# A change to a kernel

A Trainium2 kernel in raw Bass for eight cores. Each change is traced through the code before it is run; then its result is given, and at the end why.

## The inputs

From the reference program:

~~~python
kernel_name = 'mk_cond_resid_d1_seqx_r2_7c2c72'
_drawn_inputs = setup_inputs
def setup_inputs(seed: int=0):
    np.random.seed(seed)
    _w = jnp.asarray
    def _rec_inputs():
        import jax
        import jax.numpy as jnp
        _rk = jax.random.key(seed)
        x = 7.22e-05 + 1 * jax.random.normal(jax.random.fold_in(_rk, 1), (32, 512, 512), jnp.float32)
        _lenS = 512 - jax.random.randint(jax.random.fold_in(_rk, 7), (32,), 0, max(1, 512 // 4) + 1, jnp.int32)
        _lenS2 = 512 - jax.random.randint(jax.random.fold_in(_rk, 8), (32,), 0, max(1, 512 // 4) + 1, jnp.int32)
        cond_512 = 0.0061147 + 1.02565 * jax.random.normal(jax.random.fold_in(_rk, 11), (32, 256), jnp.float32)
        return (x, cond_512)
    x, cond_512 = _rec_inputs()
    def _L0_cond_setup():
        import jax, jax.numpy as jnp
        import numpy as np
        import math
        HEAD_NUM = 16
        EPS = 1e-08
        def modulated_linear(x, s, aff_w, aff_b, w, b):
            style = s @ aff_w.T + aff_b
            w_mod = w[None, :, :] * style[:, None, :]
            demod = jax.lax.rsqrt(jnp.sum(w_mod * w_mod, axis=2) + EPS)
            w_mod = w_mod * demod[:, :, None]
            return jnp.einsum('bni,boi->bno', x, w_mod) + b
        key = jax.random.key(seed)
        ks = jax.random.split(key, 6)
        B, N, F, S = (8, 512, 512, 256)
        return {'x': jax.random.normal(ks[0], (B, N, F), dtype=jnp.float32), 's': jax.random.normal(ks[1], (B, S), dtype=jnp.float32), 'k_aff_w': jax.random.normal(ks[2], (F, S), dtype=jnp.float32) * 0.02, 'k_aff_b': jnp.ones((F,), dtype=jnp.float32), 'k_w': jax.random.normal(ks[3], (F, F), dtype=jnp.float32) * 0.02, 'k_b': jnp.zeros((F,), dtype=jnp.float32), 'o_aff_w': jax.random.normal(ks[4], (F, S), dtype=jnp.float32) * 0.02, 'o_aff_b': jnp.ones((F,), dtype=jnp.float32), 'o_w': jax.random.normal(ks[5], (F, F), dtype=jnp.float32) * 0.02, 'o_b': jnp.zeros((F,), dtype=jnp.float32)}
    _L0_cond_all = _L0_cond_setup()
    _L0_cond_in = {k: v for k, v in _L0_cond_all.items() if k in ('k_aff_w', 'k_aff_b', 'k_w', 'k_b', 'o_aff_w', 'o_aff_b', 'o_w', 'o_b')}
    del _L0_cond_all
    return {'x': x, 'cond_512': cond_512, 'L0_cond_k_aff_w': _L0_cond_in['k_aff_w'], 'L0_cond_k_aff_b': _L0_cond_in['k_aff_b'], 'L0_cond_k_w': _L0_cond_in['k_w'], 'L0_cond_k_b': _L0_cond_in['k_b'], 'L0_cond_o_aff_w': _L0_cond_in['o_aff_w'], 'L0_cond_o_aff_b': _L0_cond_in['o_aff_b'], 'L0_cond_o_w': _L0_cond_in['o_w'], 'L0_cond_o_b': _L0_cond_in['o_b']}
def setup_inputs(seed=0):
    import zlib
    import numpy as np
    out = dict(_drawn_inputs(seed))
    spreads = {'L0_cond_k_aff_b': (1.0, 0.2),
     'L0_cond_k_b': (0.0, 0.1),
     'L0_cond_o_aff_b': (1.0, 0.2),
     'L0_cond_o_b': (0.0, 0.1)}
    factors = {}
    for name, (base, spread) in spreads.items():
        noise = np.random.default_rng([zlib.crc32(name.encode()), seed]).standard_normal(out[name].shape)
        drawn = base * np.exp(spread * noise) if base else spread * noise
        out[name] = jnp.asarray(drawn.astype(out[name].dtype))
    for name, factor in factors.items():
        out[name] = (out[name] * factor).astype(out[name].dtype)
    return out
~~~

## The kernel

This version passes the check below. Parts that the changes do not touch are left out, as marked.

~~~python
from contextlib import ExitStack
import concourse.bass as bass
from concourse import mybir
from concourse.alu_op_type import AluOpType as ALU
F32 = mybir.dt.float32
F32R = mybir.dt.float32r
ACT = mybir.ActivationFunctionType
AX_X = mybir.AxisListType.X
P = 128
CORES = 8
B = 32 // CORES
N, F, S = 512, 512, 256
H, D = 16, 32
C = F // P
SC = S // P
HC = H // C
G = N // P
Q = 4
QT = P // Q
PAIRS = QT // 2
OCT = QT // 8
BLK = 2 * H
NQ = B * Q
SCALE = float(D) ** -0.5
EPS = 1e-8
DMA = 16
AFF_BK, AFF_BO, BIAS_O, BIAS_KO = (C * n for n in range(4))
BIAS_K = 4 * C
COND = BIAS_K + H
PAIR_MASK = COND + SC * 32
PART = PAIR_MASK + 2
IDENT = PART + B
CONSTS = IDENT + P
HALF = P // 2
ITEMS = [("k", b, c, None) for b in range(B) for c in range(C)]
ITEMS += [("o", b, c, None) for b in range(B - 1) for c in range(C)]
ITEMS += [("o", B - 1, c, half) for half in range(2) for c in range(C)]
FIRST_O = B * C
LAST_O = FIRST_O + (B - 1) * C
ROUNDS = NQ // 2
FILLS = [[8, 9], [10, 11], [12, 13], [14, 15], [16, 17], [18, 19], [20, 21], [22, 23]]
AFTER = FILLS[-1][-1] + 1
SPLITS = {3: ("o", 0), 5: ("o", 1), 7: ("o", 2)}
HEADS = {0: [4, 5, 6, 7], 2: [8, 9], 3: [10, 11], 4: [12, 13], 5: [14, 15]}
BIASES = {3: 0, 4: 1, 6: 2}
AV_FIRST = (4, 6)
def in_other_bank(p):
    return 2 <= p < C or p >= AFTER and (p - AFTER) % 4 >= 2
def in_front(p):
    return max((o for o in range(p) if (in_other_bank(o), o % 2) == (in_other_bank(p), p % 2)), default=None)
def splits_in_front(kind, b):
    return b - 1 if kind == "k" else B - 1 + b
def place_of(c, hh):
    return C * hh + c
def build(nc, x, consts_in, turn_in, k_aff_t, k_w_t, o_aff_t, o_w_t, out):
    x_v = x.rearrange("b (c p) n -> b c p n", p=P)
    out_v = out.rearrange("b (c p) n -> b c p n", p=P)
    wk_v = k_w_t.rearrange("(c p) o -> c p o", p=P)
    with ExitStack() as ctx:
        def sb(name, shape, dtype=F32):
            return ctx.enter_context(nc.sbuf_tensor(name, shape, dtype))
        consts = sb("consts", [P, CONSTS])
        to_group = sb("to_group", [P, HC, P])
        wk = sb("wk", [P, 2, C, F], F32R)
        wo = sb("wo", [P, 2, C, F], F32R)
        style = sb("style", [P, 2, C, B])
        style_sq = sb("style_sq", [P, 2, C, 32])
        var_k = sb("var_k", [P, C, B])
        root_of_k = sb("root_of_k", [P, H, B])
        demod_k = sb("demod_k", [P, H, B])
        root_of_ko = sb("root_of_ko", [P, C, B])
        demod_ko = sb("demod_ko", [P, C, B])
        var_o = sb("var_o", [P, C, B])
        root_of_o = sb("root_of_o", [P, C, B])
        demod_o = sb("demod_o", [P, C, B])
        small = sb("small", [P, 1])
        xs = sb("xs", [P, B, C, N])
        split = sb("split", [P, 2, 2, C, N], F32R)
        ks = sb("ks", [P, G, C, P])
        kt_in = sb("kt_in", [P, H, P])
        kt = sb("kt", [P, P, H])
        kd = sb("kd", [P, G, 2 * PAIRS, BLK])
        vs = sb("vs", [P, Q * OCT, P])
        ex = sb("ex", [P, 2, 512])
        mx = sb("mx", [P, 2, 32])
        inv = sb("inv", [P, 2, 32])
        weights = sb("weights", [P, 2, 2, 512])
        pt = sb("pt", [P, 2, 2 * OCT * G // 2, P])
        ot = sb("ot", [P, 2, H, P])
        oc = sb("oc", [P, G, C, P])
        aff_o = sb("aff_o", [P, SC, F])
        rows_o = sb("rows_o", [P, F])
        prob, turned = weights[:, 0, :, :], weights[:, 1, :, :]
        wk_t = ks[:, :, :, :].rearrange("p g c t -> p g (c t)")
        wk_of = kt_in[:, :, :].rearrange("p h t -> p (h t)").rearrange("p (c f) -> p c f", c=C)
        wk_sq = ot[:, 0, :, :].rearrange("p h t -> p (h t)").rearrange("p (c f) -> p c f", c=C)
        wo_sq = ot[:, 1, :, :].rearrange("p h t -> p (h t)").rearrange("p (c f) -> p c f", c=C)
        wo_t = oc[:, :, :, :].rearrange("p g c t -> p g (c t)")
        aff_k = vs[:, :, :].rearrange("p u f -> p (u f)")[:, 0:SC * F].rearrange("p (k f) -> p k f", k=SC)
        ot_last = ot[:, (B - 1) % 2, :, :].rearrange("p h t -> p (h t)").rearrange("p (s h t) -> p s h t", s=2, h=H)
        oc_last = oc[:, :, :, :].rearrange("p g c t -> p (g c t)").rearrange("p (s g c t) -> p s g c t", s=2, g=G, c=C)
        ident = consts[:, IDENT:IDENT + P]
        cond = consts[:, COND:COND + SC * 32].rearrange("p (k b) -> p k b", k=SC)
        part = consts[:, PART:PART + B]
        pair_mask = consts[:, PAIR_MASK:PAIR_MASK + 2]
        names = """
            consts_loaded turn_loaded aff_o_loaded wo_loaded zeroed
            style_k_ps style_o_ps var_k_ps turned_k_ps var_o_ps wk_squared wo_squared wk_hi wk_lo wo_hi wo_lo
            padded parts_ps parts_out factors_k factors_ko factors_o root_k root_ko root_o split_hi split_lo proj_ps
            wk_act half_ps kt_act kt_dve oc_act proj_out kt_ready kd_landed s_ps v_ps
            max_ready shifted exp_ready sum_ready inv_ready inv_masked
            prob_ready turned pt_act pt_dve pt_pool vs_ready av_ps ot_ready x3_biased x_biased o_out stored""".split()
        s = {name: ctx.enter_context(nc.semaphore(name)) for name in names}
        def sems(name, count):
            return [ctx.enter_context(nc.semaphore(f"{name}{n}")) for n in range(count)]
        aff_k_loaded = sems("aff_k_loaded", 2)
        wk_loaded = sems("wk_loaded", C)
        x0_loaded = sems("x0_loaded", C)
        x_loaded = sems("x_loaded", B)
        kt_landed = sems("kt_landed", B)
        kt_pool = sems("kt_pool", B)
        oc_landed = sems("oc_landed", B + 1)
        oc_pool = sems("oc_pool", B + 1)
        def bank_pair(name):
            return ctx.enter_context(nc.psum_tensor(name, [P, 2, 512], F32))
        ps_p = bank_pair("ps_p")
        ps_s = bank_pair("ps_s")
        ps_v = bank_pair("ps_v")
        ps_a = bank_pair("ps_a")
        REGROUP = [(hh, g) for g in range(G) for hh in range(HC)]
        LAST_OF_SP = [REGROUP[0::3], REGROUP[0::2]]
        LAST_OF_ACT = REGROUP[1::3]
        LAST_OF_POOL = [REGROUP[2::3], REGROUP[1::2]]
        def by_group(tile):
            return tile.rearrange("p (g t) -> p g t", g=G)
        def half_of(tile, half):
            return by_group(tile)[:, :, HALF * half:HALF * half + HALF]
        def k_rows(b):
            return oc if b == 2 else ks
        OF_POOL = REGROUP[4::2]
        OF_SP = [hg for hg in REGROUP if hg not in OF_POOL]
        K_SP, K_POOL = REGROUP[0::2], REGROUP[1::2]
        def kt_dma(eng, b, hh, g):
            dst = kt_in[32 * g:32 * g + 32, C * hh:C * hh + C, :]
            return eng.dma_start(dst, k_rows(b)[32 * hh:32 * hh + 32, g, :, :])
        def kd_dma(eng, r, g):
            rows, k = slice(32 * g, 32 * g + 32), 2 * r % Q
            return eng.dma_start(kd[rows, g, :, :].rearrange("p n f -> p (n f)"),
                                 kt[rows, QT * k:QT * k + 2 * QT, :].rearrange("p t h -> p (t h)"))
        def oc_dma(eng, b, hh, g):
            return eng.dma_start(oc[32 * hh:32 * hh + 32, g, :, :], ot[32 * g:32 * g + 32, b % 2, HC * hh:HC * hh + HC, :])
        def oc_last_dma(eng, half, hh, g):
            return eng.dma_start(oc_last[32 * hh:32 * hh + 32, half, g, :, :],
                                 ot_last[32 * g:32 * g + 32, half, HC * hh:HC * hh + HC, :])
        def operand(kind, b, i, half):
            if kind == "k":
                return xs[:, b, i, :]
            return oc[:, :, i, :] if half is None else oc_last[:, half, :, i, :]
        def bank_of(p):
            return (ps_a if in_other_bank(p) else ps_p)[:, p % 2, :]
        def late_bank(p):
            return (ps_v if p < 2 else ps_s)[:, p % 2, :]
        block = ctx.enter_context(nc.Block())
        @block.sync
        def _(sp):
            def load():
                affine = k_aff_t.rearrange("(k p) i -> p k i", p=P)
                sp.dma_start(aff_k[:, :, 0:F // 2], affine[:, :, 0:F // 2]).then_inc(aff_k_loaded[0], DMA)
                sp.dma_start(consts[:, :], consts_in).then_inc(s["consts_loaded"], DMA)
                for c in range(2):
                    sp.dma_start(wk_t[:, c, :], wk_v[c]).then_inc(wk_loaded[c], DMA)
                    sp.dma_start(xs[:, 0, c, :], x_v[0, c]).then_inc(x0_loaded[c], DMA)
                sp.dma_start(aff_k[:, :, F // 2:F], affine[:, :, F // 2:F]).then_inc(aff_k_loaded[1], DMA)
                for c in range(2, C):
                    sp.dma_start(wk_t[:, c, :], wk_v[c]).then_inc(wk_loaded[c], DMA)
                for c in range(2, C):
                    sp.dma_start(xs[:, 0, c, :], x_v[0, c]).then_inc(x0_loaded[c], DMA)
                sp.dma_start(to_group[:, :, :], turn_in).then_inc(s["turn_loaded"], DMA)
                sp.dma_start(xs[:, 1, :, :], x_v[1].rearrange("c p n -> p c n")).then_inc(x_loaded[1], DMA)
                sp.dma_start(wo_t[:, :, :], o_w_t.rearrange("(c p) o -> p c o", p=P)).then_inc(s["wo_loaded"], DMA)
                sp.dma_start(aff_o[:, :, :], o_aff_t.rearrange("(k p) i -> p k i", p=P)).then_inc(s["aff_o_loaded"], DMA)
            def load_x(b):
                sp.dma_start(xs[:, b, :, :], x_v[b].rearrange("c p n -> p c n")).then_inc(x_loaded[b], DMA)
            def regroup_k(b, part):
                sp.wait_ge(s["proj_out"], C * b)
                if b > 1:
                    sp.wait_ge(s["kt_ready"], Q * (b - 1))
                for hh, g in K_SP[4 * part:4 * part + 4]:
                    kt_dma(sp, b, hh, g).then_inc(kt_landed[b], DMA)
            def diagonal(r):
                if r < 2:
                    sp.wait_ge(s["kt_dve"], C)
                else:
                    sp.wait_ge(s["kt_ready"], 2 * r - 2)
                if r == 0:
                    sp.wait_ge(s["zeroed"], 1)
                else:
                    sp.wait_ge(s["s_ps"], r)
                for g in range(G):
                    kd_dma(sp, r, g).then_inc(s["kd_landed"], DMA)
            def regroup_out(b, part):
                sp.wait_ge(s["ot_ready"], Q * b + Q)
                if b == 0:
                    sp.wait_ge(kt_landed[2], len(K_SP) * DMA)
                    sp.wait_ge(kt_pool[2], len(K_POOL) * DMA)
                else:
                    sp.wait_ge(s["split_lo"], C * (B - 1 + b))
                for hh, g in OF_SP[part]:
                    oc_dma(sp, b, hh, g).then_inc(oc_landed[b], DMA)
            def regroup_last(half):
                sp.wait_ge(s["ot_ready"], NQ - 2 + 2 * half)
                if half == 0:
                    sp.wait_ge(s["split_lo"], C * (2 * B - 2))
                for hh, g in LAST_OF_SP[half]:
                    oc_last_dma(sp, half, hh, g).then_inc(oc_landed[B - 1 + half], DMA)
            def store(b, c):
                done = C * b + c + 1 if b < B - 1 else C * B + c + 1
                sp.wait_ge(s["o_out"], done)
                sp.dma_start(out_v[b, c], xs[:, b, c, :]).then_inc(s["stored"], DMA)
            load()
            sp.wait_ge(s["proj_ps"], C)
            load_x(2)
            diagonal(0)
            load_x(3)
            diagonal(1)
            for part in range(2):
                regroup_k(1, part)
            diagonal(2)
            regroup_k(2, 0)
            diagonal(3)
            regroup_k(2, 1)
            regroup_out(0, slice(0, 4))
            diagonal(4)
            regroup_out(0, slice(4, 10))
            diagonal(5)
            for part in range(2):
                regroup_k(3, part)
            regroup_out(1, slice(0, 5))
            diagonal(6)
            regroup_out(1, slice(5, 10))
            diagonal(7)
            for c in range(C):
                store(0, c)
            regroup_out(2, slice(0, 10))
            for c in range(2):
                store(1, c)
            regroup_last(0)
            regroup_last(1)
            for c in range(2, C):
                store(1, c)
            for b in range(2, B):
                for c in range(C):
                    store(b, c)
            sp.wait_ge(s["stored"], B * C * DMA)
        @block.tensor
        def _(pe):
            def warm_up(bank, count):
                pe.wait_ge(s["padded"], 2)
                zeros = ex[:, 0, 0:2 * P]
                for _ in range(count):
                    nc.tensor.matmul(bank[:, 0:2 * P], zeros[:, 0:P], zeros, start=True, stop=True)
            def style_k(bank, half):
                if half == 0:
                    pe.wait_ge(s["consts_loaded"], DMA)
                pe.wait_ge(aff_k_loaded[half], DMA)
                for c in range(2 * half, 2 * half + 2):
                    for k in range(SC):
                        last = nc.tensor.matmul(bank[:, B * c:B * c + B], aff_k[:, k, P * c:P * c + P],
                                                cond[:, k, 0:B], start=(k == 0), stop=(k == SC - 1))
                last.then_inc(s["style_k_ps"], 1)
            def style_o(bank):
                pe.wait_ge(s["kt_act"], C)
                pe.wait_ge(s["aff_o_loaded"], DMA)
                for c in range(C):
                    for k in range(SC):
                        last = nc.tensor.matmul(bank[:, B * c:B * c + B], aff_o[:, k, P * c:P * c + P],
                                                cond[:, k, 0:B], start=(k == 0), stop=(k == SC - 1))
                last.then_inc(s["style_o_ps"], 1)
            def partial_rows(bank, chunks, columns, rows):
                for k in range(chunks):
                    last = nc.tensor.matmul(bank[32 * k:32 * k + 32, :], columns[:, k, :], rows[:, k, :],
                                            start=True, stop=True)
                last.then_inc(s["parts_ps"], 1)
            def sum_parts(n, chunks, rows, bank, done):
                pe.wait_ge(s["parts_out"], n)
                used = slice(0, 32 * chunks)
                for c in range(C):
                    last = nc.tensor.matmul(bank[:, B * c:B * c + B], rows[used, P * c:P * c + P], part[used, :],
                                            start=True, stop=True)
                last.then_inc(s[done], 1)
            def turn_variance(bank):
                pe.wait_ge(s["turn_loaded"], DMA)
                pe.wait_ge(s["factors_k"], 5)
                for hh in range(HC):
                    last = nc.tensor.matmul(bank[:, C * B * hh:C * B * hh + C * B], to_group[:, hh, :],
                                            var_k[:, :, :].rearrange("p c b -> p (c b)"), start=True, stop=True)
                last.then_inc(s["turned_k_ps"], 1)
            def bank_free(p):
                o = in_front(p)
                if p in (AFTER + 2, AFTER + 3):
                    pe.wait_ge(s["ot_ready"], NQ - 2 + p % 2 + 1)
                elif o < C:
                    pe.wait_ge(s["kt_act"], o + 1)
                elif o < FIRST_O:
                    pe.wait_ge(s["proj_out"], o - C + 1)
                else:
                    pe.wait_ge(s["o_out"], o - FIRST_O + 1)
            def first_keys(p, half):
                bank = bank_of(p) if half == 0 else late_bank(p)
                for hh in range(HC):
                    for i in range(2 * half, 2 * half + 2):
                        if p == 0 and hh == 0:
                            pe.wait_ge(s["wk_act"], i + 1)
                            pe.wait_ge(x0_loaded[i], DMA)
                        for g in range(G):
                            last = nc.tensor.matmul(bank[32 * g:32 * g + 32, P * hh:P * hh + P],
                                                    wk_of[:, i, P * p + D * hh:P * p + D * hh + D],
                                                    xs[:, 0, i, P * g:P * g + P], start=(i % 2 == 0), stop=(i % 2 == 1))
                last.then_inc(s["half_ps" if half == 0 else "proj_ps"], 1)
            def projection(p):
                kind, b, c, half = ITEMS[p]
                w, w_lo = (wk, s["wk_lo"]) if kind == "k" else (wo, s["wo_lo"])
                n = splits_in_front(kind, b)
                bank = bank_of(p)
                if half is not None:
                    bank = bank[:, 0:G * HALF]
                operands = C * n + (C if half else 0)
                bank_free(p)
                for i in range(C):
                    if c == 0:
                        pe.wait_ge(s["split_lo"], operands + i + 1)
                        if n in (0, B - 1):
                            pe.wait_ge(w_lo, i + 1)
                    for a, d in ((0, 0), (0, 1), (1, 0)):
                        moving = split[:, n % 2, d, i, :]
                        if half is not None:
                            moving = half_of(moving, half)
                        last = nc.tensor.matmul(bank, w[:, a, i, P * c:P * c + P], moving,
                                                start=(i == 0 and a == d), stop=(i == C - 1 and a == 1))
                last.then_inc(s["proj_ps"], 1)
            def scores(r):
                pe.wait_ge(s["kd_landed"], (r + 1) * G * DMA)
                if r > 0:
                    pe.wait_ge(s["shifted"], 2 * r)
                for q in (2 * r, 2 * r + 1):
                    for u in range(OCT):
                        for pair in range(4):
                            tok = QT * (q % Q) + 8 * u + 2 * pair
                            column = 64 * (OCT * (q % 2) + u)
                            for half in range(2):
                                rows = slice(64 * half, 64 * half + 64)
                                last = nc.tensor.matmul(
                                    ps_s[32 * pair:32 * pair + 32, half, column:column + 64],
                                    kt[rows, tok:tok + 2, :].rearrange("p t h -> p (t h)"),
                                    kd[rows, 2 * half:2 * half + 2, PAIRS * (q % 2) + 4 * u + pair, :],
                                    start=True, stop=True)
                last.then_inc(s["s_ps"], 1)
            def values(q):
                k = q % Q
                if q >= 2:
                    pe.wait_ge(s["vs_ready"], q - 1)
                for u in range(OCT):
                    tok = QT * k + 8 * u
                    last = nc.tensor.transpose(ps_v[:, q % 2, P * u:P * u + P],
                                               kt[:, tok:tok + 8, :].rearrange("p t h -> p (t h)"), ident)
                last.then_inc(s["v_ps"], 1)
            def attention(r):
                pe.wait_ge(s["vs_ready"], 2 * r + 2)
                pe.wait_ge(s["pt_act"], 2 * r + 2)
                pe.wait_ge(s["pt_dve"], 2 * r + 2)
                pe.wait_ge(s["pt_pool"], 2 * r + 2)
                if r > 0:
                    pe.wait_ge(s["ot_ready"], 2 * r)
                elif r == 0:
                    pe.wait_ge(s["factors_o"], 3)
                for q in (2 * r, 2 * r + 1):
                    for u in range(OCT):
                        n = OCT * (q % 2) + u
                        for g in range(G):
                            for half in range(2):
                                rows = slice(64 * half, 64 * half + 64)
                                last = nc.tensor.matmul(
                                    ps_a[32 * g:32 * g + 32, half, 64 * n:64 * n + 64],
                                    vs[rows, OCT * (q % Q) + u, 32 * g:32 * g + 32],
                                    pt[rows, g // 2, 2 * n + g % 2, 64 * half:64 * half + 64],
                                    start=True, stop=True)
                last.then_inc(s["av_ps"], 1)
            warm_up(ps_s[:, 1, :], 4)
            style_k(ps_v[:, 0, :], 0)
            warm_up(ps_s[:, 1, :], 9)
            first_keys(0, 0)
            style_k(ps_v[:, 0, :], 1)
            first_keys(1, 0)
            pe.wait_ge(s["factors_k"], 4)
            pe.wait_ge(s["wk_squared"], C)
            partial_rows(ps_v[:, 1, :], C, style_sq[:, 0, :, :], wk_sq)
            first_keys(2, 0)
            sum_parts(1, C, ex[:, 0, :], ps_s[:, 0, :], "var_k_ps")
            first_keys(3, 0)
            turn_variance(ps_s[:, 1, :])
            first_keys(0, 1)
            first_keys(1, 1)
            first_keys(2, 1)
            pe.wait_ge(s["factors_k"], 9)
            first_keys(3, 1)
            style_o(ps_a[:, 0, :])
            projection(C)
            projection(C + 1)
            pe.wait_ge(s["factors_o"], 2)
            pe.wait_ge(s["wo_squared"], C)
            partial_rows(ps_a[:, 1, :], C, style_sq[:, 1, :, :], wo_sq)
            projection(C + 2)
            sum_parts(2, C, rows_o[:, :], ps_a[:, 0, :], "var_o_ps")
            projection(C + 3)
            for r in range(ROUNDS):
                scores(r)
                values(2 * r)
                values(2 * r + 1)
                if r in AV_FIRST:
                    attention(r - 1)
                projection(FILLS[r][0])
                if r > 0 and r not in AV_FIRST:
                    attention(r - 1)
                for p in FILLS[r][1:]:
                    projection(p)
            attention(ROUNDS - 1)
            for p in range(AFTER, len(ITEMS)):
                projection(p)
        @block.scalar
        def _(act):
            def weight_high(w, w_t, i, done):
                nc.scalar.activation(w[:, 0, i, :], w_t[:, i, :], ACT.Copy).then_inc(s[done], 1)
            def scale_wk(i):
                act.wait_ge(wk_loaded[i], DMA)
                act.wait_ge(s["factors_k"], 1 + i // 2 * 2)
                nc.scalar.activation(wk_of[:, i, :], wk_t[:, i, :], ACT.Copy,
                                     scale=style[:, 0, i, 0:1]).then_inc(s["wk_act"], 1)
            def split_high(kind, b, i, half=None):
                dst = split[:, splits_in_front(kind, b) % 2, 0, i, :]
                if kind == "o":
                    dst = by_group(dst) if half is None else half_of(dst, half)
                nc.scalar.activation(dst, operand(kind, b, i, half), ACT.Copy,
                                     scale=style[:, "ko".index(kind), i, b:b + 1]).then_inc(s["split_hi"], 1)
            def slot_free(kind, b):
                n = splits_in_front(kind, b)
                if n >= 2:
                    act.wait_ge(s["proj_ps"], C * n)
            def split_x(b, i):
                if i == 0:
                    slot_free("k", b)
                    act.wait_ge(x_loaded[b], DMA)
                split_high("k", b, i)
            def split_out(b, i):
                if i == 0:
                    slot_free("o", b)
                    act.wait_ge(oc_landed[b], len(OF_SP) * DMA)
                    act.wait_ge(oc_pool[b], len(OF_POOL) * DMA)
                split_high("o", b, i)
            def split_last_out(half):
                b = B - 1
                if half == 0:
                    slot_free("o", b)
                act.wait_ge(oc_landed[b + half], len(LAST_OF_SP[half]) * DMA)
                act.wait_ge(oc_pool[B - 1 + half], len(LAST_OF_POOL[half]) * DMA)
                if half == 0:
                    act.wait_ge(s["oc_act"], len(LAST_OF_ACT) * DMA)
                for i in range(C):
                    split_high("o", b, i, half)
            def first_keys_out(p):
                _, b, c, _ = ITEMS[p]
                act.wait_ge(s["half_ps"], p + 1)
                for hh in range(HC):
                    n = place_of(c, hh)
                    last = nc.scalar.activation(kt[:, :, n], bank_of(p)[:, P * hh:P * hh + P], ACT.Identity,
                                                bias=consts[:, BIAS_K + n:BIAS_K + n + 1],
                                                scale=demod_k[:, n, b:b + 1])
                last.then_inc(s["kt_act"], 1)
            def regroup_last():
                act.wait_ge(s["ot_ready"], NQ - 2)
                act.wait_ge(s["split_lo"], C * (2 * B - 2))
                for hh, g in LAST_OF_ACT:
                    oc_last_dma(act, 0, hh, g).then_inc(s["oc_act"], DMA)
            def project_out(p):
# ... lines 484 to 491 left out
                elif b == 3 and c == 0:
                    act.wait_ge(kt_landed[1], len(K_SP) * DMA)
                    act.wait_ge(kt_pool[1], len(K_POOL) * DMA)
                nc.scalar.activation(k_rows(b)[:, :, c, :], by_group(bank_of(p)), ACT.Identity,
                                     bias=consts[:, BIAS_KO + c:BIAS_KO + c + 1],
                                     scale=demod_ko[:, c, b:b + 1]).then_inc(s["proj_out"], 1)
            def add_bias(b, c):
                rows = xs[:, b, c, :]
                if b == 0:
                    act.wait_ge(s["proj_ps"], C)
                else:
                    act.wait_ge(s["split_lo"], C * b)
                nc.scalar.activation(rows, rows, ACT.Identity,
                                     bias=consts[:, BIAS_O + c:BIAS_O + c + 1]).then_inc(s["x_biased"], 1)
            def load_sqrt():
                act.wait_ge(s["padded"], 1)
                nc.scalar.activation(small[:, :], small[:, :], ACT.Sqrt)
            def load_exp():
                nc.scalar.activation(small[:, :], consts[:, BIAS_O:BIAS_O + 1], ACT.Exp)
            def parts_out(n, bank, rows):
                act.wait_ge(s["parts_ps"], n)
                nc.scalar.activation(rows, bank, ACT.Copy).then_inc(s["parts_out"], 1)
            def exps(q):
                act.wait_ge(s["shifted"], q + 1)
                nc.scalar.activation(ex[:, q % 2, :], ex[:, q % 2, :], ACT.Exp, scale=SCALE).then_inc(s["exp_ready"], 1)
            def spread(q):
                act.wait_ge(s["turned"], q + 1)
                if q == 0:
                    act.wait_ge(s["zeroed"], 2)
                if q >= 2:
                    act.wait_ge(s["av_ps"], q // 2)
                for pair in range(2):
                    rows = slice(32 * pair, 32 * pair + 32)
                    last = nc.scalar.activation(
                        pt[rows, q % 2, :, 32 * pair:32 * pair + 32],
                        turned[rows, q % 2, :].rearrange("p (n f) -> p n f", f=32), ACT.Copy)
                last.then_inc(s["pt_act"], 1)
            def values_out(q):
                k = q % Q
                act.wait_ge(s["v_ps"], q + 1)
                if q >= Q:
                    act.wait_ge(s["av_ps"], q // 2 - 1)
                nc.scalar.activation(vs[:, OCT * k:OCT * k + OCT, :],
                                     ps_v[:, q % 2, :].rearrange("p (u f) -> p u f", u=OCT),
                                     ACT.Copy).then_inc(s["vs_ready"], 1)
            def attention_out(r, half):
                b, k = divmod(2 * r, Q)
# ... lines 539 to 542 left out
                if b < B - 1:
                    dst = ot[:, b % 2, :, QT * k:QT * k + 2 * QT]
                else:
                    dst = ot_last[:, k // 2, :, :]
                nc.scalar.activation(dst.rearrange("p h (n e t) -> p e n t h", e=2, t=4)[:, half, :, :, :],
# ... lines 548 to 584 left out
            for r in range(ROUNDS):
# ... lines 586 to 601 left out
                if r in BIASES:
                    for c in range(C if r == 3 else 2):
                        add_bias(BIASES[r], c)
                if FILLS[r][1] < FIRST_O:
# ... lines 606 to 620 left out
        def _(dve):
            def weight_low(w, w_t, i, high, done):
                dve.wait_ge(s[high], i + 1)
                nc.vector.tensor_tensor(w[:, 1, i, :], w_t[:, i, :], w[:, 0, i, :].bitcast(F32),
                                        ALU.subtract).then_inc(s[done], 1)
            def split_low(kind, b, i, half=None):
                n = splits_in_front(kind, b)
                high, low = split[:, n % 2, 0, i, :], split[:, n % 2, 1, i, :]
                if kind == "o":
                    high, low = (by_group(t) if half is None else half_of(t, half) for t in (high, low))
                dve.wait_ge(s["split_hi"], C * n + (C if half else 0) + i + 1)
                nc.vector.scalar_tensor_tensor(out=low, in0=operand(kind, b, i, half),
                                               scalar=style[:, "ko".index(kind), i, b:b + 1], in1=high.bitcast(F32),
                                               op0=ALU.mult, op1=ALU.subtract).then_inc(s["split_lo"], 1)
            def styles(m, bank, chunks, done, n):
                bias = consts[:, (AFF_BK, AFF_BO)[m]:(AFF_BK, AFF_BO)[m] + C]
                cols = slice(B * chunks.start, B * chunks.stop)
                nc.vector.tensor_tensor(style[:, m, chunks, :], bank[:, cols].rearrange("p (c b) -> p c b", b=B),
                                        bias[:, chunks].unsqueeze(2).to_broadcast([P, chunks.stop - chunks.start, B]),
                                        ALU.add).then_inc(s[done], 1)
                dve.wait_ge(s[done], n)
                nc.vector.tensor_tensor(style_sq[:, m, chunks, 0:B], style[:, m, chunks, :], style[:, m, chunks, :],
                                        ALU.mult).then_inc(s[done], 1)
            def add_eps(var, bank, ready, done):
                dve.wait_ge(s[ready], 1)
                nc.vector.tensor_scalar(var, bank[:, 0:C * B].rearrange("p (c b) -> p c b", c=C),
                                        EPS, None, ALU.add).then_inc(s[done], 1)
            def inverse_root(var, tmp, res, root, done, n):
                dve.wait_ge(s[root], 1)
                nc.vector.reciprocal(res, tmp).then_inc(s[done], 1)
                dve.wait_ge(s[done], n + 1)
                nc.vector.tensor_tensor(tmp, res, res, ALU.mult).then_inc(s[done], 1)
                dve.wait_ge(s[done], n + 2)
                nc.vector.scalar_tensor_tensor(out=tmp, in0=tmp, scalar=-0.5, in1=var,
                                               op0=ALU.mult, op1=ALU.mult).then_inc(s[done], 1)
                dve.wait_ge(s[done], n + 3)
                nc.vector.scalar_tensor_tensor(out=res, in0=tmp, scalar=1.5, in1=res,
                                               op0=ALU.add, op1=ALU.mult).then_inc(s[done], 1)
            def first_keys_out(p):
                _, b, c, _ = ITEMS[p]
                dve.wait_ge(s["proj_ps"], p + 1)
                dve.wait_ge(s["kt_act"], p + 1)
                for hh in range(HC):
                    n = place_of(c, hh)
                    last = nc.vector.scalar_tensor_tensor(out=kt[:, :, n], in0=late_bank(p)[:, P * hh:P * hh + P],
                                                          scalar=demod_k[:, n, b:b + 1], in1=kt[:, :, n],
                                                          op0=ALU.mult, op1=ALU.add)
                last.then_inc(s["kt_dve"], 1)
            def by_token(tile):
                return tile.rearrange("p (n j) -> p n j", j=H)
            def across(columns):
                return columns.unsqueeze(2).to_broadcast([P, 32, H])
            def maxima(q):
                r = q % 2
                dve.wait_ge(s["s_ps"], q // 2 + 1)
                nc.vector.tensor_reduce(mx[:, r, :], by_token(ps_s[:, r, :]), AX_X, ALU.max).then_inc(s["max_ready"], 1)
            def shift(q):
                r = q % 2
                if q >= 2:
                    dve.wait_ge(s["prob_ready"], q - 1)
                dve.wait_ge(s["max_ready"], q + 1)
                nc.vector.tensor_tensor(by_token(ex[:, r, :]), by_token(ps_s[:, r, :]), across(mx[:, r, :]),
                                        ALU.subtract).then_inc(s["shifted"], 1)
            def sums(q):
                r = q % 2
                dve.wait_ge(s["exp_ready"], q + 1)
                nc.vector.tensor_reduce(mx[:, r, :], by_token(ex[:, r, :]), AX_X, ALU.add).then_inc(s["sum_ready"], 1)
            def inverses(q):
                r = q % 2
                dve.wait_ge(s["sum_ready"], q + 1)
                nc.vector.reciprocal(inv[:, r, :], mx[:, r, :]).then_inc(s["inv_ready"], 1)
            def mask_inverses(q):
                pairs = inv[:, q % 2, :].rearrange("p (n t) -> p n t", t=2)
                dve.wait_ge(s["inv_ready"], q + 1)
                nc.vector.tensor_tensor(pairs, pairs, pair_mask.unsqueeze(1).to_broadcast([P, 16, 2]),
                                        ALU.mult).then_inc(s["inv_masked"], 1)
            def turn(q):
                r = q % 2
                dve.wait_ge(s["prob_ready"], q + 1)
                if q >= 2:
                    dve.wait_ge(s["pt_act"], q - 1)
                    dve.wait_ge(s["pt_pool"], q - 1)
                nc.vector.transpose(turned[:, r, :], prob[:, r, :]).then_inc(s["turned"], 1)
            def spread(q):
                dve.wait_ge(s["turned"], q + 1)
                if q == 0:
                    dve.wait_ge(s["zeroed"], 2)
                if q >= 2:
                    dve.wait_ge(s["av_ps"], q // 2)
                rows = slice(32 * 2, 32 * 2 + 32)
                nc.vector.tensor_copy(
                    pt[rows, q % 2, :, 32 * 2:32 * 2 + 32],
                    turned[rows, q % 2, :].rearrange("p (n f) -> p n f", f=32)).then_inc(s["pt_dve"], 1)
            def finish(p):
                _, b, c, half = ITEMS[p]
                rows = xs[:, b, c, :]
                bank = bank_of(p)
                if half is not None:
                    rows, bank = half_of(rows, half), by_group(bank[:, 0:G * HALF])
                dve.wait_ge(s["proj_ps"], p + 1)
                if b == B - 1:
                    dve.wait_ge(s["x3_biased"], c + 1)
                else:
                    dve.wait_ge(s["x_biased"], C * b + c + 1)
                nc.vector.scalar_tensor_tensor(out=rows, in0=bank, scalar=demod_o[:, c, b:b + 1], in1=rows,
# ... lines 726 to 731 left out
            for half in range(2):
                dve.wait_ge(s["style_k_ps"], half + 1)
                styles(0, ps_v[:, 0, :], slice(2 * half, 2 * half + 2), "factors_k", 2 * half + 1)
            add_eps(var_k[:, :, :], ps_s[:, 0, :], "var_k_ps", "factors_k")
            for i in range(2):
# ... lines 737 to 747 left out
            dve.wait_ge(s["style_o_ps"], 1)
            styles(1, ps_a[:, 0, :], slice(0, C), "factors_o", 1)
            for i in range(C):
                split_low("k", 2, i)
# ... lines 752 to 756 left out
            for r in range(ROUNDS):
# ... lines 758 to 767 left out
                if r == 0:
                    for i in range(2):
                        split_low("k", B - 1, i)
                if r > 0 and r - 1 not in SPLITS and FILLS[r - 1][1] >= FIRST_O:
                    finish(FILLS[r - 1][1])
                sums(q0)
# ... lines 774 to 800 left out
        def _(pool):
            def square(w_t, w_sq, i, done):
                nc.gpsimd.tensor_tensor(w_sq[:, i, :], w_t[:, i, :], w_t[:, i, :], ALU.mult).then_inc(s[done], 1)
            def normalize(q):
                r = q % 2
                pool.wait_ge(s["inv_masked"], q + 1)
                if q >= 2:
                    pool.wait_ge(s["turned"], q - 1)
                nc.gpsimd.tensor_tensor(prob[:, r, :].rearrange("p (n j) -> p n j", j=H),
                                        ex[:, r, :].rearrange("p (n j) -> p n j", j=H),
                                        inv[:, r, :].unsqueeze(2).to_broadcast([P, 32, H]),
                                        ALU.mult).then_inc(s["prob_ready"], 1)
            def spread(q):
                pool.wait_ge(s["prob_ready"], q // 2 * 2 + 2)
                pool.wait_ge(s["turned"], q + 1)
                if q >= 2:
                    pool.wait_ge(s["av_ps"], q // 2)
                rows = slice(32 * 3, 32 * 3 + 32)
                nc.gpsimd.tensor_copy(
                    pt[rows, q % 2, :, 32 * 3:32 * 3 + 32],
                    turned[rows, q % 2, :].rearrange("p (n f) -> p n f", f=32)).then_inc(s["pt_pool"], 1)
            def regroup_k(b):
                pool.wait_ge(s["proj_out"], C * b)
                if b > 1:
                    pool.wait_ge(s["kt_ready"], Q * (b - 1))
                for hh, g in K_POOL:
                    kt_dma(pool, b, hh, g).then_inc(kt_pool[b], DMA)
            def heads_together(q):
                b, k = divmod(q, Q)
                if k == 0:
                    pool.wait_ge(kt_landed[b], len(K_SP) * DMA)
                    pool.wait_ge(kt_pool[b], len(K_POOL) * DMA)
                pool.wait_ge(s["v_ps"], q - Q + 1)
                nc.gpsimd.tensor_copy(kt[:, QT * k:QT * k + QT, :],
                                      kt_in[:, :, QT * k:QT * k + QT].rearrange("p h t -> p t h")
                                      ).then_inc(s["kt_ready"], 1)
            def regroup_out(b):
                pool.wait_ge(s["ot_ready"], Q * b + Q)
                if b == 0:
                    pool.wait_ge(kt_landed[2], len(K_SP) * DMA)
                    pool.wait_ge(kt_pool[2], len(K_POOL) * DMA)
                else:
                    pool.wait_ge(s["split_lo"], C * (B - 1 + b))
                for hh, g in OF_POOL:
                    oc_dma(pool, b, hh, g).then_inc(oc_pool[b], DMA)
            def regroup_last(half):
                pool.wait_ge(s["ot_ready"], NQ - 2 + 2 * half)
                if half == 0:
                    pool.wait_ge(s["split_lo"], C * (2 * B - 2))
                for hh, g in LAST_OF_POOL[half]:
                    oc_last_dma(pool, half, hh, g).then_inc(oc_pool[B - 1 + half], DMA)
            def add_bias(b, c):
                rows = xs[:, b, c, :]
                pool.wait_ge(s["split_lo"], C * b)
                nc.gpsimd.tensor_tensor(rows, rows, consts[:, BIAS_O + c:BIAS_O + c + 1].to_broadcast([P, N]),
                                        ALU.add).then_inc(s["x3_biased"], 1)
            nc.gpsimd.memset(kd[:, :, :, :], 0.0).then_inc(s["zeroed"], 1)
            for i in range(C):
                pool.wait_ge(wk_loaded[i], DMA)
                square(wk_t, wk_sq, i, "wk_squared")
            nc.gpsimd.memset(pt[:, :, :, :], 0.0).then_inc(s["zeroed"], 1)
            pool.wait_ge(s["wo_loaded"], DMA)
            pool.wait_ge(s["wk_lo"], C)
            for i in range(C):
                square(wo_t, wo_sq, i, "wo_squared")
            regroup_k(1)
            for r in range(ROUNDS):
                if r > 0:
                    pool.wait_ge(s["pt_pool"], 2 * r)
                normalize(2 * r)
                normalize(2 * r + 1)
                spread(2 * r)
                spread(2 * r + 1)
                pool.wait_ge(s["pt_pool"], 2 * r + 2)
                for q in HEADS.get(r, []):
                    heads_together(q)
                if r in (1, 3):
                    regroup_k(r // 2 + 2)
                if r in (2, 4, 6):
                    regroup_out(r // 2 - 1)
            for half in range(2):
                regroup_last(half)
            for c in range(C):
                add_bias(B - 1, c)
def kernel(x, cond_512, L0_cond_k_aff_w, L0_cond_k_aff_b, L0_cond_k_w, L0_cond_k_b,
           L0_cond_o_aff_w, L0_cond_o_aff_b, L0_cond_o_w, L0_cond_o_b):
    import numpy as np
    import concourse.bacc as bacc
    from concourse.bass_utils import run_bass_kernel_spmd
    def columns(v):
        return np.asarray(v).reshape(-1, P).T
    token = np.arange(P)[:, None] % BLK // H
    pair_mask = (token == np.arange(2)[None, :]).astype(np.float32)
    part = (np.arange(P)[:, None] % 32 == np.arange(B)[None, :]).astype(np.float32)
    row = np.arange(P)[:, None]
    to_group = np.stack([(row == D * hh + np.arange(P)[None, :] % D) for hh in range(HC)], axis=1).astype(np.float32)
    bias_k = np.tile(np.asarray(L0_cond_k_b).reshape(C, HC, D).transpose(2, 1, 0).reshape(D, H), (G, 1))
    x, cond = np.asarray(x), np.asarray(cond_512)
    shared = {
        "turn": np.ascontiguousarray(to_group),
        "k_aff_t": np.ascontiguousarray(np.asarray(L0_cond_k_aff_w).T),
        "k_w_t": np.ascontiguousarray(np.asarray(L0_cond_k_w).T),
        "o_aff_t": np.ascontiguousarray(np.asarray(L0_cond_o_aff_w).T),
        "o_w_t": np.ascontiguousarray(np.asarray(L0_cond_o_w).T),
    }
    per_core = []
    for core in range(CORES):
        own = slice(B * core, B * core + B)
        cond_t = np.zeros((P, SC, 32), np.float32)
        cond_t[:, :, 0:B] = cond[own].T.reshape(SC, P, B).transpose(1, 0, 2)
        consts = np.concatenate([columns(L0_cond_k_aff_b), columns(L0_cond_o_aff_b), columns(L0_cond_o_b),
                                 columns(L0_cond_k_b), bias_k, cond_t.reshape(P, -1), pair_mask, part, np.eye(P, dtype=np.float32)], axis=1)
        per_core.append({"x": np.ascontiguousarray(x[own].transpose(0, 2, 1)),
                         "consts": np.ascontiguousarray(consts), **shared})
    nc = bacc.Bacc("TRN2", target_bir_lowering=False, num_devices=CORES)
    args = [nc.dram_tensor(f"in_{name}", a.shape, F32, kind="ExternalInput").ap() for name, a in per_core[0].items()]
    out = nc.dram_tensor("out", (B, F, N), F32, kind="ExternalOutput").ap()
    build(nc, *args, out)
    got = run_bass_kernel_spmd(nc, [{f"in_{k}": a for k, a in one.items()} for one in per_core],
                               core_ids=list(range(CORES)))
    return np.concatenate([got.results[c]["out"].transpose(0, 2, 1) for c in range(CORES)])
~~~

## The check

Each version is built for the chip and then run in the instruction-level simulator with its race detector on. The run must end, and the outputs must be finite and agree with the reference within bounds. A version can fail by a data race, a semaphore race, a deadlock, NaN or inf, wrong values, a read of memory that it has not written, or a refusal by the build. The simulator fills memory that was never written with NaN and refuses most reads of bytes that still belong to an earlier tile. The race detector takes semaphore waits and drains, with what follows from them, as order. Queue order serves between TensorE's matmuls and transposes, except in the row-tile case below; on another engine it does not order a compute instruction's write after an earlier compute instruction's read, whatever the distance. It also counts as data races, when nothing orders them, two engines on one PSUM bank and 32-partition quadrant, reads included; two matmuls from different row tiles of one tiling mode into one bank and quadrant; and two Pool instructions in which different Q7 cores both read or both write the same 16 partitions, the cores being counted from each operand's start partition. A wait on an engine's compute instruction covers its earlier compute instructions. Most reads of SBUF or PSUM bytes last written under another tensor's name are refused, padding included.

## Change 1, to the kernel above

~~~diff
--- before.py
+++ after.py
@@ -42,6 +42,8 @@
 AFTER = FILLS[-1][-1] + 1
 SPLITS = {3: ("o", 0), 5: ("o", 1), 7: ("o", 2)}
 HEADS = {0: [4, 5, 6, 7], 2: [8, 9], 3: [10, 11], 4: [12, 13], 5: [14, 15]}
+HEADS_FIRST = (0, 4)
+HEADS_DONE = {0: 2, 4: 10}
 BIASES = {3: 0, 4: 1, 6: 2}
 AV_FIRST = (4, 6)
 def in_other_bank(p):
@@ -139,7 +141,8 @@
             return oc if b == 2 else ks
         OF_POOL = REGROUP[4::2]
         OF_SP = [hg for hg in REGROUP if hg not in OF_POOL]
-        K_SP, K_POOL = REGROUP[0::2], REGROUP[1::2]
+        K_SP = REGROUP[0::3][:5]
+        K_POOL = [hg for hg in REGROUP if hg not in K_SP]
         def kt_dma(eng, b, hh, g):
             dst = kt_in[32 * g:32 * g + 32, C * hh:C * hh + C, :]
             return eng.dma_start(dst, k_rows(b)[32 * hh:32 * hh + 32, g, :, :])
@@ -229,15 +232,14 @@
             regroup_k(2, 0)
             diagonal(3)
             regroup_k(2, 1)
-            regroup_out(0, slice(0, 4))
             diagonal(4)
-            regroup_out(0, slice(4, 10))
+            regroup_out(0, slice(0, 10))
             diagonal(5)
             for part in range(2):
                 regroup_k(3, part)
-            regroup_out(1, slice(0, 5))
+            regroup_out(1, slice(0, 3))
             diagonal(6)
-            regroup_out(1, slice(5, 10))
+            regroup_out(1, slice(3, 10))
             diagonal(7)
             for c in range(C):
                 store(0, c)
@@ -366,17 +368,17 @@
                 last.then_inc(s["v_ps"], 1)
             def attention(r):
                 pe.wait_ge(s["vs_ready"], 2 * r + 2)
-                pe.wait_ge(s["pt_act"], 2 * r + 2)
-                pe.wait_ge(s["pt_dve"], 2 * r + 2)
-                pe.wait_ge(s["pt_pool"], 2 * r + 2)
                 if r > 0:
                     pe.wait_ge(s["ot_ready"], 2 * r)
                 elif r == 0:
                     pe.wait_ge(s["factors_o"], 3)
-                for q in (2 * r, 2 * r + 1):
-                    for u in range(OCT):
-                        n = OCT * (q % 2) + u
-                        for g in range(G):
+                for pair in range(2):
+                    pe.wait_ge(s["pt_act"], 2 * r + pair + 1)
+                    pe.wait_ge(s["pt_dve"], 2 * r + pair + 1)
+                    pe.wait_ge(s["pt_pool"], 2 * r + pair + 1)
+                    for n in range(2 * OCT):
+                        q, u = 2 * r + n // OCT, n % OCT
+                        for g in (2 * pair, 2 * pair + 1):
                             for half in range(2):
                                 rows = slice(64 * half, 64 * half + 64)
                                 last = nc.tensor.matmul(
@@ -403,8 +405,8 @@
             first_keys(2, 1)
             pe.wait_ge(s["factors_k"], 9)
             first_keys(3, 1)
+            projection(C)
             style_o(ps_a[:, 0, :])
-            projection(C)
             projection(C + 1)
             pe.wait_ge(s["factors_o"], 2)
             pe.wait_ge(s["wo_squared"], C)
@@ -870,9 +872,14 @@
                 normalize(2 * r)
                 normalize(2 * r + 1)
                 spread(2 * r)
+                if r in HEADS_FIRST:
+                    pool.wait_ge(s["pt_pool"], 2 * r + 1)
+                    for q in HEADS[r][:2]:
+                        heads_together(q)
+                    pool.wait_ge(s["kt_ready"], HEADS_DONE[r])
                 spread(2 * r + 1)
                 pool.wait_ge(s["pt_pool"], 2 * r + 2)
-                for q in HEADS.get(r, []):
+                for q in HEADS.get(r, [])[2 if r in HEADS_FIRST else 0:]:
                     heads_together(q)
                 if r in (1, 3):
                     regroup_k(r // 2 + 2)
~~~

### Trace

1. Hunks in order.
 - New constants: `HEADS_FIRST = (0, 4)` and `HEADS_DONE = {0: 2, 4: 10}`.
 - `K_SP`/`K_POOL` are split anew; this touches kt_in, `kt_landed` and `kt_pool`.
 - SP: `regroup_out(0, ...)` becomes one piece after `diagonal(4)`; `regroup_out(1, ...)` is cut at 3 instead of 5.
 - `attention`: the pt waits are taken per `pair` and the loops become pair, n, g, half; this touches ps_a, vs, pt and `av_ps`.
 - PE start: `projection(C)` moves ahead of `style_o` (ps_p bank 0, ps_a bank 0).
 - Pool: in rounds 0 and 4 two `heads_together` calls go between the spreads, with waits on `pt_pool` and `kt_ready`.

2. Regroup split. REGROUP has 16 entries. `REGROUP[0::3]` is 0,3,6,9,12,15; `[:5]` keeps 0,3,6,9,12, so K_POOL holds the other 11 and the union is 16 with no repeats. SP slices `K_SP[4 * part:4 * part + 4]` for part 0 and 1 give 4 + 1 = 5 DMAs, so `kt_landed` reaches 80. The printed waits use `len(K_SP) * DMA` = 80 and `len(K_POOL) * DMA` = 176, the full counts. The Trainium skill's DMA page says only the full count means the data has landed, and these are full counts. Destinations are the same pieces as before, only the issuer differs. Pool's `regroup_k` has the same `proj_out` and `kt_ready` waits as SP's, so kt_in is protected in both.

3. SP order. OF_POOL is `REGROUP[4::2]`, 6 entries, so OF_SP has 10. `slice(0, 10)`, and `slice(0, 3)` with `slice(3, 10)`, cover all 10 once. Does delaying the first four of batch 0 close a cycle? Act's `split_out(0, ...)` waits for all 10, and six of them already stood after `diagonal(4)`. That diagonal needs `kt_ready` 6 (heads 4 to 9) and `s_ps` 4 (scores(3)). Neither needs an o projection, since those start at p = 16 in round 4. The cut for batch 1 leaves `diagonal(6)` between two nonempty pieces as before. No new dependency.

4. Attention: does pair 0 need only the first spread? `spread(q)` writes `pt[rows, q % 2, ...]`, and the matmul reads `pt[rows, g // 2, ...]`. With g in (2·pair, 2·pair+1), g // 2 = pair. Pair 0 in round r waits for 2r + 1, which is spread(2r), index 0; pair 1 waits 2r + 2, index 1. For r = 0 that is 1 then 2; r = 3: 7, 8; r = 7: 15, 16. All three spreaders are waited on. Zero blocks come from the memset, earlier on Pool, covered by `pt_pool`.

5. Same loop, indices. n = 0..7 gives q = 2r + n // 4, u = n % 4; `vs[rows, OCT * (q % Q) + u, ...]`, columns 64n and pt index 2n + g % 2 agree with the former body. Each (bank, quadrant, column) gets one start/stop matmul, so no accumulation is split. Rows 0:64 write bank 0 and rows 64:128 write bank 1, so different row tiles do not meet in one bank.

6. Does starting earlier hit old ps_a readers? `ot_ready` 2r still precedes everything for r > 0; r = 0 waits `factors_o` 3, past DVE's read of the summed parts, and PE's `sum_parts` had waited `parts_out` 2 for Act's read. Could spread(2r+1) overwrite pt while the previous attention reads? Each spread waits `av_ps` q // 2, incremented by the last matmul of pair 1; TensorE matmuls complete in order per the Trainium skill's TensorE page. Ordered.

7. `projection(C)` before `style_o`. Its bank is ps_p[:, 0]; `in_front(4)` = 0, so it waits `kt_act` 1, after Act's read. `style_o` keeps `kt_act` 4 before writing ps_a bank 0, and `partial_rows` in ps_a bank 1 is still later. The real question is a cycle: projection(4) needs `split_lo` 1..4 and `wk_lo` 1..4, while DVE stands at `dve.wait_ge(s["style_o_ps"], 1)`. After that wait the printed lines go directly from `styles(1, ...)` to `split_low("k", 2, i)`, which is n = 1, counts 5 to 8. So batch 1's four lie ahead of the wait, in the omitted lines. The position of `wk_lo` is also in omitted lines (737 to 747 or 752 to 756). Nothing printed puts it after; that spot stays unseen. What `style_o_ps` releases, `factors_o` 1 and 2, is awaited in print by PE only later and by DVE itself.

8. Pool, round 0. After spread(0): `pt_pool` 1, heads 4 and 5, `kt_ready` 2, spread(1). Head 4 needs `kt_landed[1]` 80, `kt_pool[1]` 176 and `v_ps` 1; head 5 needs `v_ps` 2. SP issues its five after `diagonal(1)`, which needs `s_ps` 1. `values(0)` and `values(1)` wait on no Pool result. `proj_out` 4 was already met by Pool's own `regroup_k(1)`. `pt_pool` 2 is wanted by attention(0) in round 1 and `turn(3)`, both later. No cycle.

9. Pool, round 4. spread(8) needs `av_ps` 4: attention(3), which PE runs after `values(8)`, `values(9)`. Heads 12 and 13 need `v_ps` 9 and 10 and batch 3's regroup; SP reaches it after `diagonal(5)`: `kt_ready` 8 (heads 4 to 11), `s_ps` 5. Pool's share was issued in round 3. After heads 12, 13 `kt_ready` is 10, matching HEADS_DONE. Round 4's remaining list is `[]`, round 0's is [6, 7]; none is lost or doubled.

10. kt overwrite. Heads 4, 5 write tokens 0..63. Readers: diagonal(0), landed before scores(0); scores(0), values(0), values(1), covered by `v_ps` 1 and 2: values(1) reads tokens 32..63, and head 5 waits for it. diagonal(1) reads 64..127, disjoint. Round 4 repeats this with diagonal(4) and diagonal(5).

11. Q7 cores. `spread` starts at partition 96 on 32 partitions, so cores 0 and 1 serve what cores 6 and 7 serve in `heads_together`. The Trainium skill's GPSIMD page says consecutive Pool instructions are no barrier. `pool.wait_ge(s["pt_pool"], 2 * r + 1)` separates spread from heads; `pool.wait_ge(s["kt_ready"], HEADS_DONE[r])` separates heads from the second spread; `pt_pool` 2r + 2 follows that. Both directions are closed with exact values.

12. Weighing. The riskiest new access is spread(2r + 1) behind full-width heads on other cores, closed by the `kt_ready` wait at 2 and 10. The only remainder is the omitted DVE lines ahead of `style_o_ps`, where a hang would need `wk_lo` after that wait. The forecast is a pass.

Verdict before the run: it passes the check (chance of passing: 88 in 100).

### Result

The version passed the check.

## Why change 1 passed

A near version failed with a data race:

~~~text
RaceCondition: Serialization hazard (Pool instruction with Q7 core 0 reading SBUF partitions 96-111 then Pool instruction with Q7 core 6 reading SBUF partitions 96-111): the earlier instruction is Pool instruction #29 and engine Pool is only synchronized with Pool instructions through #28 when the current instruction issues; two Q7 cores both reading, or both writing, the same 16 SBUF partitions at the same time can corrupt data and hang the Pool engine (seen on trn2 hardware). Make the Pool engine wait for the earlier instruction's completion before it issues the current one.
Earlier instruction:
[cut]
~~~

From that version to this one:

~~~diff
--- before.py
+++ after.py
@@ -44,4 +44,5 @@
 HEADS = {0: [4, 5, 6, 7], 2: [8, 9], 3: [10, 11], 4: [12, 13], 5: [14, 15]}
 HEADS_FIRST = (0, 4)
+HEADS_DONE = {0: 2, 4: 10}
 BIASES = {3: 0, 4: 1, 6: 2}
 AV_FIRST = (4, 6)
@@ -367,16 +368,16 @@
                 last.then_inc(s["v_ps"], 1)
             def attention(r):
+                pe.wait_ge(s["vs_ready"], 2 * r + 2)
                 if r > 0:
                     pe.wait_ge(s["ot_ready"], 2 * r)
                 elif r == 0:
                     pe.wait_ge(s["factors_o"], 3)
-                for q in (2 * r, 2 * r + 1):
-                    pe.wait_ge(s["vs_ready"], q + 1)
-                    pe.wait_ge(s["pt_act"], q + 1)
-                    pe.wait_ge(s["pt_dve"], q + 1)
-                    pe.wait_ge(s["pt_pool"], q + 1)
-                    for u in range(OCT):
-                        n = OCT * (q % 2) + u
-                        for g in range(G):
+                for pair in range(2):
+                    pe.wait_ge(s["pt_act"], 2 * r + pair + 1)
+                    pe.wait_ge(s["pt_dve"], 2 * r + pair + 1)
+                    pe.wait_ge(s["pt_pool"], 2 * r + pair + 1)
+                    for n in range(2 * OCT):
+                        q, u = 2 * r + n // OCT, n % OCT
+                        for g in (2 * pair, 2 * pair + 1):
                             for half in range(2):
                                 rows = slice(64 * half, 64 * half + 64)
@@ -873,6 +874,8 @@
                 spread(2 * r)
                 if r in HEADS_FIRST:
+                    pool.wait_ge(s["pt_pool"], 2 * r + 1)
                     for q in HEADS[r][:2]:
                         heads_together(q)
+                    pool.wait_ge(s["kt_ready"], HEADS_DONE[r])
                 spread(2 * r + 1)
                 pool.wait_ge(s["pt_pool"], 2 * r + 2)
~~~

The change puts `heads_together`, a Pool copy over all 128 partitions, between the two Pool `spread` copies, whose operands start at partition 96. Cores are counted from the operand's start partition, so core 0 serves partitions 96-111 in `spread` and core 6 serves them in `heads_together`. The GPSIMD page states that consecutive Pool instructions are no barrier between cores; the message adds that two cores both reading, or both writing, the same 16 partitions is a hazard.

Two lines keep this right. `pool.wait_ge(s["pt_pool"], 2 * r + 1)` completes the first spread before the first head copy. `pool.wait_ge(s["kt_ready"], HEADS_DONE[r])` completes the head copies, at counts 2 and 10, before the second spread.

The near version lacked both. Its message names core 0 reading 96-111 and then core 6 reading 96-111, with Pool synchronized only through #28 when #29 is the earlier instruction. That order, core 0 first, fits a spread followed by a head copy: likely `spread(0)` then `heads_together(4)`, since the listing is cut. The opposite pair, head copy then `spread(2 * r + 1)`, was equally open there but was not reported in what is printed. The rewritten `attention` loop also differs between the versions, but it issues no Pool instruction, and PE first reaches it in round 1, after the `v_ps` 1 that `heads_together(4)` waits for, so it has no part in this message. The near loop had a separate fault, not reported in what is printed: at `q = 2 * r` it waited only for count `2 * r + 1`, yet with `g` over all of `range(G)` it also read `pt` index 1, which `spread(2 * r + 1)` writes.

On a chip. No chip run of this version is shown, and a pass in the simulator leaves that open.

The trace in hindsight. The forecast was right. Step 11 decided it: it named cores 0 and 1 against 6 and 7 and closed both directions with exact counts. Recounted: `kt_ready` is 2 after heads 4 and 5, and 10 after heads 12 and 13; K_SP has 5 entries and K_POOL 11, so 80 and 176; `pt_pool` is 1 and 9 between the spreads of rounds 0 and 4. Step 7 rested on left-out DVE lines, the place of `wk_lo`; the pass settles that no hang arises there in the simulator.

To carry over. When a full-width Pool copy is moved between Pool copies whose operands start at another partition, check for a completion wait on each side of it, with the exact count reached at that point.
